# A change to a kernel

A Trainium2 kernel in raw Bass. Each change is traced through the code before it is run; then its result is given, and at the end why.

## The inputs

The reference program's inputs, by name, type and shape:

~~~text
x: float32 [3125, 256]
src: int32 [50000]
dst: int32 [50000]
edge_attr_128: float32 [50000, 128]
edge_type_8: int32 [50000]
edge_weight: float32 [50000]
node_vec1: float32 [3125, 1]
node_vec1_n2: float32 [3125, 1]
L0_gnn_W1: float32 [256, 256]
L0_gnn_al1: float32 [4, 64]
L0_gnn_ar1: float32 [4, 64]
L0_gnn_W2: float32 [256, 256]
L0_gnn_al2: float32 [4, 64]
L0_gnn_ar2: float32 [4, 64]
L1_gnn_z_in: float32 [512, 256]
L1_gnn_z_out: float32 [512, 256]
L1_gnn_W_cent: float32 [1, 256]
L1_gnn_b_cent: float32 [256]
L1_gnn_W_vor: float32 [1, 256]
L1_gnn_b_vor: float32 [256]
L1_gnn_W_sum: float32 [128, 256]
L1_gnn_b_sum: float32 [256]
L2_gnn_weight: float32 [8, 8192]
L3_gnn_c1_w1: float32 [256, 256]
L3_gnn_c1_b1: float32 [256]
L3_gnn_c1_w2: float32 [256, 256]
L3_gnn_c1_b2: float32 [256]
L3_gnn_c1_g: float32 [256]
L3_gnn_c1_b: float32 [256]
L3_gnn_bn1_g: float32 [256]
L3_gnn_bn1_b: float32 [256]
L3_gnn_c2_w1: float32 [256, 256]
L3_gnn_c2_b1: float32 [256]
L3_gnn_c2_w2: float32 [256, 256]
L3_gnn_c2_b2: float32 [256]
L3_gnn_c2_g: float32 [256]
L3_gnn_c2_b: float32 [256]
L3_gnn_bn2_g: float32 [256]
L3_gnn_bn2_b: float32 [256]
~~~

## The kernel

This version passes the check below. Parts that the changes do not touch are left out, as marked.

~~~python
# ... lines 1 to 3 stand in the diff
ALU = mybir.AluOpType
ACT = mybir.ActivationFunctionType
AX = mybir.AxisListType
F32 = mybir.dt.float32
I32 = mybir.dt.int32
BF16 = mybir.dt.bfloat16
U8 = mybir.dt.uint8
P = 128
N = 3125
E = 50000
D = 256
HEADS = 4
HD = D // HEADS
KD = D // P
AD = 128
RELS = 8
NT = -(-N // P)
NP = NT * P
EC = -(-E // P) + 1
EP = EC * P
HC = EC // 2
PAIRS = EC // 2
T = PAIRS + NT - 1
UB = PAIRS // 2
RING = 28
RELEASE = 3
TURN = 20
NHOT = 5
# ... lines 32 to 44 left out
AW = 130
ARING = 64
ALOAD = 4
GROUP = 7
GROUPS = HC // GROUP
# ... lines 50 to 55 stand in the diff
def pool_chunks(u, gat, by_row):
    return 1 if u in by_row or (u == PAIRS - 1 and not gat) else 2
class Signal:
    def __init__(self, sem):
        self.sem = sem
        self.at = 0
def gnn_program(nc, t, out):
    life = ExitStack()
    def sb(name, shape, dt=F32, scope=None):
        return (scope or life).enter_context(nc.sbuf_tensor(name, shape, dt))
    def psum(name, shape, dt=F32, scope=None):
        return (scope or life).enter_context(nc.psum_tensor(name, shape, dt))
    phase_sems = []
    def sem(name):
        phase_sems.append(nc.alloc_semaphore(name))
        return phase_sems[-1]
# ... lines 72 to 77 left out
    def dram(name, shape, dt=F32):
        return nc.dram_tensor(name, shape, dt, kind="Internal").ap()
    feat_d = dram("feat_d", [NP, D])
    mid_d = dram("mid_d", [NP, D])
    term_d = dram("term_d", [NP, D])
    rel_d = dram("rel_d", [NP * RELS, D])
    weight_d = dram("weight_d", [PAIRS, 2 * P * HEADS])
    lo_d = dram("lo_d", [2, EC, P], BF16)
# ... lines 86 to 91 stand in the diff
    ones = sb("ones", [P, P])
    lane = sb("lane", [P, P])
# ... lines 94 to 112 left out
    class Steps:
        def __init__(self, tag, scope, gat, attr=None, signals=sem, by_row=()):
# ... lines 115 to 130 left out
            for u in range(PAIRS):
                at = pair_landed[u % RING]
                at.at += 16 * pool_chunks(u, gat, by_row)
                self.landed.append(at.at)
    def gather_pairs(pool, g, table, index, ring):
        for u in range(PAIRS):
            if u >= RING:
                pool.wait_ge(g.slot_free, u - RING + 1 + RELEASE)
            for j in range(pool_chunks(u, g.gat, g.by_row)):
# ... lines 140 to 142 left out
                ).then_inc(pair_landed[u % RING].sem, 16)
    def fetch_row(eng, g, n, p, at, table, ring):
        row = bass.RuntimeValue.of_register_unchecked(at, min_val=0, max_val=(table.shape[0] - 1) * ROW)
        eng.dma_start(ring[p:p + 1, g.by_row[n] % RING, 1, 0:D].bitcast(U8),
                      table.rearrange("n f -> (n f)").bitcast(U8)[bass.ds(row, ROW)].unsqueeze(0))           .then_inc(g.rows_landed[n % 2], 16)
    def sp_gather_rows(sp, tag, g, table, index, ring):
        for n, u in enumerate(g.by_row):
# ... lines 150 to 153 left out
            for q in range(0, SP_ROWS, ROW_REGS):
                w = min(ROW_REGS, SP_ROWS - q)
                at = [sp.alloc_register(f"{tag}_at{n}_{q + k}") for k in range(w)]
# ... lines 157 to 159 left out
    def act_gather_rows(act, tag, g, table, index, ring):
        lasts = [act.alloc_register(f"{tag}_last{k}") for k in range(LASTS)]
        done = act.alloc_register(f"{tag}_done")
        for u in range(PAIRS):
# ... lines 164 to 168 left out
            act.wait_ge(pair_landed[u % RING].sem, g.landed[u])
# ... lines 170 to 174 left out
            if n < len(g.by_row):
                rest = P - SP_ROWS
                for k in range(rest * share // ROW_STEP, rest * (share + 1) // ROW_STEP):
                    p = SP_ROWS + k
                    if k % ROW_REGS == 0:
                        w = min(ROW_REGS, P - p)
                        at = [act.alloc_register(f"{tag}_at{n}_{p + x}") for x in range(w)]
                        act.reg_load(at, index[n:n + 1, p:p + w])
                    fetch_row(act, g, n, p, at[k % ROW_REGS], table, ring)
    def ready_pairs(act, tag, g, ring):
        lasts = [act.alloc_register(f"{tag}_last{k}") for k in range(RING)]
        done = act.alloc_register(f"{tag}_done")
        with act.Fori(0, PAIRS // RING) as i:
            act.reg_load(lasts, lastT[0:1, bass.ds(RING * i, RING)])
            for k in range(RING):
# ... lines 190 to 193 left out
                act.wait_ge(pair_landed[k].sem, 32 * i + g.landed[k])
                act.copy(ring[:, k, :, D:D + HEADS],
                         exC[:, bass.ds(u, 1), :, :].rearrange("p u j h -> p (u j) h"))
                for j in range(2):
                    for h in range(HEADS):
                        part_of_row = ring[:, k, j, h * HD:(h + 1) * HD]
# ... lines 200 to 206 stand in the diff
            if q < n:
                if q >= ARING // ALOAD:
                    sp.wait_ge(g.attr_done, NHOT + ALOAD * (q + 1) - ARING + NT - 1)
                at = ALOAD * q % ARING
                sp.dma_start(aring[:, at:at + ALOAD, :], rows[:, ALOAD * q:ALOAD * (q + 1), :])\
                  .then_inc(g.attr_landed[q % 4], 16)
# ... lines 213 to 218 stand in the diff
        main_tile, attr_tile, attr_slot = (dve.alloc_register(f"{tag}_{x}")
                                           for x in ("tile", "attr_tile", "attr_slot"))
        row = 32 * (2 + (g.attr or 0))
        rest = NT - 1
        def make_hot(s, k):
            dve.wait_ge(g.step_done, s + 1)
            if g.gat:
                last = dve.tensor_tensor(
                    hot[:, k % NHOT, :, :], lane[:, :].unsqueeze(1).to_broadcast([P, 2, P]),
                    dlocT[:, bass.ds(s, 1), :].rearrange("p s j -> p (s j)").unsqueeze(2)
                    .to_broadcast([P, 2, P]), ALU.is_equal)
            else:
                for j in range(2):
                    last = dve.tensor_scalar(hot[:, k % NHOT, j, :], lane[:, :],
# ... lines 233 to 242 left out
        def add_step(s, k, tile):
            dve.wait_ge(g.step_done, s + (NHOT + 1))
            dve.wait_ge(g.added, s + NHOT)
            dve.tensor_tensor(acc[:, tile, 0:g.width], acc[:, tile, 0:g.width],
                              ps[k % NHOT][:, 0:g.width], ALU.add).then_inc(g.added, 1)
        def add_attr(s, k, tile):
            dve.wait_ge(g.attr_done, s + (NHOT + 1))
            dve.wait_ge(g.attr_added, s + NHOT)
# ... lines 251 to 281 left out
    def multiply_steps(pe, tag, g, ring, hot, ps, hot_a=None, aring=None, ps_a=None):
# ... lines 283 to 286 left out
        pe.sem_inc(g.step_done, NHOT)
        pe.sem_inc(g.added, NHOT)
        if g.attr is not None:
            pe.sem_inc(g.attr_done, NHOT)
            pe.sem_inc(g.attr_added, NHOT)
        with pe.Fori(0, T // TURN) as i:
            pe.reg_load(regs, slots[row:row + 1, bass.ds(TURN * i, TURN)])
            for k in range(TURN):
                s = TURN * i + k
                if g.attr is not None:
# ... lines 297 to 301 left out
                    pe.matmul(ps_a[k % NHOT][:, 0:AW - 1], hot_a[:, k % NHOT, :],
                              aring[:, slot, 0:AW - 1], start=True, stop=True).then_inc(g.attr_done, 1)
# ... lines 304 to 310 left out
                for j in range(2):
                    last = pe.matmul(ps[k % NHOT][:, 0:g.width], hot[:, k % NHOT, j, :],
                                     ring[:, slot, j, 0:g.width], start=(j == 0), stop=(j == 1))
                last.then_inc(g.step_done, 1)
# ... lines 315 to 323 stand in the diff
    attr_pos = sb("attr_pos", [P, EC], I32, gat)
    src_f = sb("src_f", [P, EC], scope=gat)
    hi_f = sb("hi_f", [P, 2, EC], scope=gat)
    el_er = sb("el_er", [P, 2 * HEADS, NT], scope=gat)
    total = sb("total", [P, NT], scope=gat)
    ends = sb("ends", [P, NT], scope=gat)
    offset = sb("offset", [P, NT], scope=gat)
    den = sb("den", [P, NT, HEADS], scope=gat)
    col_i = sb("col_i", [32, 2], I32, gat)
    col_f = sb("col_f", [32, 2], scope=gat)
    bound = sb("bound", [32, 4], scope=gat)
    upper = sb("upper", [P, 2], scope=gat)
    edge_col = sb("edge_col", [P, 2 * HEADS], scope=gat)
    carry_p = sb("carry_p", [P, HEADS], scope=gat)
# ... lines 338 to 340 left out
    def carve(area, at, shape, dt=F32):
# ... lines 342 to 384 left out
    stage = carve(arena_flat, 0, (5, D))
# ... lines 386 to 388 left out
    prod = carve(arena_flat, 2832, (KD, D))
# ... lines 390 to 397 left out
    aring = carve(arena_flat, 0, (ARING, AW))
    hot = carve(arena_flat, ARING * AW, (NHOT, 2, P))
# ... lines 400 to 402 left out
    term_rows = term_d.rearrange("(n p) f -> n p f", p=P)
# ... lines 404 to 409 left out
    p_weight, p_attr = wide[0][:, 0, :], wide[0][:, 1, :]
# ... lines 411 to 415 left out
    s_consts, s_ready, s_src, s_srcf, s_ids, s_last_load, s_edge_rows, s_w, s_low = (
        sem(x) for x in ("constants_int", "constants_ready", "src_load", "src_floats", "ids_load", "last_load", "rows_load",
                         "projection_load", "lo_written"))
    s_x = [sem(f"x_load{k}") for k in range(5)]
# ... lines 420 to 425 stand in the diff
        sem(x) for x in ("rank_total", "rank_prefix", "attr_places", "ints", "lo_turned", "lo_copied"))
    s_stats, s_root, s_scale, s_wx, s_row, s_turn, s_turned, s_proj, s_feat = (
        sem(x) for x in ("ln0_stats", "ln0_root", "ln0_scale", "projection_ready", "row_made", "row_turned",
                         "turn_copied", "projected", "feat_copied"))
    stored = [sem(f"feat_stored{k}") for k in range(5)]
    kept = [sem(f"mid_stored{k}") for k in range(3)]
    s_mul, s_neg, s_exp, s_tab, s_ones = (
        sem(x) for x in ("rows_divided", "rows_negated", "rows_raised", "table_ready", "ones_column"))
    s_src_hot, s_dst_hot, s_abs, s_look, s_pick, s_sum = (
        [sem(f"{x}{l}") for l in range(2)]
        for x in ("src_hot", "dst_hot", "dst_apart", "looked_up", "picked", "summed"))
    lo_ready = [[sem(f"lo_ready{l}_{k}") for k in range(4)] for l in range(2)]
    s_e, s_l1, s_l2, s_tr, s_ex, s_exw, s_rows, s_xt = (
        sem(x) for x in ("scores", "edge_columns", "carries", "columns_turned", "raised", "weights_written",
                         "weight_rows", "weights_turned"))
    s_sp, s_cmp, s_tiles, s_expand, s_expanded, s_rel, s_rt, s_acol, s_abound, s_acmp, s_atile = (
        sem(x) for x in ("last_spread", "steps_cmp", "steps_tile", "steps_expand", "steps_expanded", "steps_rel",
                         "steps_turned", "attr_columns", "attr_bounds", "attr_cmp", "attr_tiles"))
    steps = [Steps(f"ga{l}", gat, True, l) for l in range(2)]
# ... lines 445 to 447 left out
    def stage_attr(sp, g):
# ... lines 449 to 451 left out
        sp.dma_start(abuf[:, k, :, 0:AD], attr_v[:, GROUP * g:GROUP * (g + 1), :]).then_inc(staged[k], 16)
# ... lines 453 to 455 left out
    def load_weights(sp, l):
        w, al, ar = weights[l]
        sp.dma_start(wx[:, :, 0:D], w.rearrange("(c p) m -> p c m", p=P)).then_inc(s_w, 16)
# ... lines 459 to 464 stand in the diff
        if l == 0:
            for g in range(BUFS):
                stage_attr(sp, GROUPS + g)
# ... lines 468 to 474 stand in the diff
            at = GROUP * g
            pool.wait_ge(staged[g % BUFS], 32 * (g // BUFS + 1))
            for k in range(GROUP):
                pool.indirect_dma_start(
                    out=attr_d, in_=abuf[:, g % BUFS, k, :], in_offset=None,
                    out_offset=bass.IndirectOffsetOnAxis(ap=attr_pos[:, at + k:at + k + 1], axis=0),
                ).then_inc(scattered[g % BUFS], 16)
    def rank_half(dve, h):
        at = h * HC
        flat, mk_flat = running.rearrange("p n j -> p (n j)"), mk.rearrange("p n j -> p (n j)")
        dve.tensor_tensor(mk, tile_no[:, :].unsqueeze(2).to_broadcast([P, NT, HC]),
                          hi_f[:, 0, at:at + HC].unsqueeze(1).to_broadcast([P, NT, HC]), ALU.is_equal)
        dve.drain()
        dve.tensor_tensor_scan(flat, ones[:, 0:1].to_broadcast([P, NT * HC]), mk_flat, 0.0, ALU.mult, ALU.add)
# ... lines 489 to 518 left out
        dve.scalar_tensor_tensor(out=attr_pos[:, at:at + HC], in0=pos_i[:, 0, :], scalar=float(HC),
                                 in1=pos[:, :], op0=ALU.mult, op1=ALU.add).then_inc(s_pos, 1)
# ... lines 521 to 525 left out
    def first_norm(dve):
# ... lines 527 to 535 left out
        dve.wait_ge(s_root, 1)
        dve.reciprocal(rstd[:, :], rstd[:, :])
        dve.drain()
        dve.scalar_tensor_tensor(out=shift[:, :], in0=mv[:, :, 0], scalar=-1.0, in1=rstd[:, :],
                                 op0=ALU.mult, op1=ALU.mult).then_inc(s_scale, 1)
    def fold_attention(dve, l):
        dve.wait_ge(s_w, 48 * (l + 1))
# ... lines 543 to 633 left out
    def spread_tables(pe):
# ... lines 635 to 643 left out
        for q in range(2):
            for b in range(2):
                for j in range(2):
                    at = (2 * b + j) * UB
# ... lines 648 to 841 left out
    def pe_look(pe, l):
        def group(c, k):
# ... lines 844 to 846 left out
            for j in range(4):
                for q in range(2):
                    at = (2 * j + q) % 4 * P
# ... lines 850 to 914 left out
    def pe_softmax(pe, l):
        for way in range(2):
# ... lines 917 to 921 left out
            pe.transpose(banks[1][:, 0:HEADS], carry[:, 2, :], ident[0:HEADS, 0:HEADS]).then_inc(s_tr, 1)
# ... lines 923 to 930 left out
    def act_softmax(act, l):
# ... lines 932 to 934 left out
        act.dma_start(weight_d.rearrange("e (q h) -> (e q) h", h=HEADS).rearrange("(p j) h -> p (j h)", p=P),
                      e[:, :, :].rearrange("p j h -> p (j h)")).then_inc(s_exw, 16)
        act.wait_ge(s_exw, 16 * (l + 1))
        act.dma_start(rows[0:UB, :, :], weight_d.rearrange("(b u) f -> u b f", b=2)).then_inc(s_rows, 16)
    s_made, s_exc = sem("tables_made"), sem("weights_in_place")
    with nc.Block() as block:
        @block.sync
        def _(sp):
            sp.dma_start(src_i, t["src"].rearrange("(p j) -> p j", p=P)).then_inc(s_src, 16)
            sp.wait_ge(s_enc_zero, 1)
            for q, name in enumerate(("cent", "ones", "vor", "ones")):
                sp.dma_start(enc_l[q:q + 1, :], t[name].unsqueeze(0)).then_inc(s_enc_in, 16)
            for q, (w, b) in enumerate((("L1_gnn_W_cent", "L1_gnn_b_cent"), ("L1_gnn_W_vor", "L1_gnn_b_vor"))):
                sp.dma_start(enc_r[2 * q:2 * q + 1, q * D:(q + 1) * D], t[w]).then_inc(s_enc_in, 16)
                sp.dma_start(enc_r[2 * q + 1:2 * q + 2, q * D:(q + 1) * D], t[b].unsqueeze(0)).then_inc(s_enc_in, 16)
# ... lines 950 to 966 left out
            for n in range(NT):
                sp.wait_ge(s_term, n + 1)
                sp.dma_start(term_rows[n, :, :], sigb[:, n % 3, 0:D]).then_inc(term_stored[n % 3], 16)
# ... lines 970 to 974 left out
            sp.wait_ge(steps[0].step_done, T + NHOT)
            sp.wait_ge(steps[0].attr_done, T + NHOT)
            load_weights(sp, 1)
# ... lines 978 to 983 stand in the diff
            pool.iota(consts_i[:, T:T + 1], pattern=[[0, 1]], base=0, channel_multiplier=1).then_inc(s_consts, 1)
            pool.memset(enc_r, 0.0).then_inc(s_enc_zero, 1)
            pool.memset(ones[:, :], 1.0)
            pool.memset(ident[:, :], 0.0)
# ... lines 988 to 990 left out
            pool.affine_select(out=ident[:, :], in_=ident[:, :], compare_op=ALU.not_equal, fill=1.0,
# ... lines 992 to 997 left out
            pool.memset(acc_a[:, :, :], 0.0).then_inc(s_ready, 1)
            for n in range(NT):
                pool.wait_ge(s_sig, n + 1)
                pool.tensor_tensor(sigb[:, n % 3, 0:D], sigb[:, n % 3, 0:D], sigb[:, n % 3, D:2 * D], ALU.add)\
                    .then_inc(s_term, 1)
# ... lines 1003 to 1014 left out
        def _(act):
            for n in range(NT):
                act.wait_ge(s_enc, n + 1)
                wait_from(act, term_stored[n % 3], 16 * (n // 3))
# ... lines 1019 to 1031 left out
        def _(dve):
# ... lines 1033 to 1072 left out
            dve.wait_ge(steps[0].added, T + NHOT)
# ... lines 1074 to 1079 left out
        def _(pe):
# ... lines 1081 to 1089 left out
            for n in range(8):
                if n >= 2:
                    pe.wait_ge(s_loc, n - 1)
                pe.transpose(p_lo[n % 2][0:QC, 0:P], low_f[:, n // 4, (n % 4) * QC:(n % 4 + 1) * QC],
                             ident[:, :]).then_inc(s_lot, 1)
# ... lines 1095 to 1099 left out
            multiply_steps(pe, "ga0", steps[0], ring, hot, ps, hot_a, aring, ps_a)
# ... lines 1101 to 1103 left out
            multiply_steps(pe, "ga1", steps[1], ring, hot, ps, hot_a, aring, ps_a)
    end_phase()
    gat.close()
    end_phase()
    gat.close()
    X = sb("X", [P, NT, D])
    HB = sb("HB", [P, NT, D])
    def middle():
        s_in = [sem(f"mid_load{c}") for c in range(6)]
# ... lines 1113 to 1127 stand in the diff
        NST = 4
# ... lines 1129 to 1136 stand in the diff
            eps = sb("mid_eps", [P, 1], scope=scope)
            deg_f = sb("mid_deg_f", [P, 2, NT], scope=scope)
            deg_i = sb("mid_deg_i", [P, 2, NT], I32, scope)
            st = sb("mid_stats", [P, 2, 3, 6], scope=scope)
# ... lines 1141 to 1147 stand in the diff
            p_attr = [psum(f"mid_p_attr{k}", [P, 512], scope=scope) for k in range(2)]
            p_turn = [psum(f"mid_p_turn{k}", [P, 512], scope=scope) for k in range(2)]
            p_rel = [psum(f"mid_p_rel{k}", [P, 512], scope=scope) for k in range(4)]
# ... lines 1151 to 1176 stand in the diff
                    for b in range(8):
                        here = b % 4 * SUB
                        sp.dma_start(blocks[here:here + SUB, b // 4, :, here:here + SUB], w[b])\
# ... lines 1180 to 1186 stand in the diff
                          .then_inc(s_rst[n % NST], 16)
                    for k in range(NST):
                        sp.wait_ge(s_rst[k], 16 * len(range(k, NT, NST)))
                @block.gpsimd
# ... lines 1191 to 1217 stand in the diff
                        for g in range(2):
                            if n:
# ... lines 1220 to 1244 stand in the diff
                            if n >= 2:
                                pe.wait_ge(s_htc, n - 1)
                            for c in range(KD):
# ... lines 1248 to 1256 stand in the diff
                        c, g = q // 2, q % 2
# ... lines 1258 to 1265 stand in the diff
                                act.wait_ge(s_norm, i - 1)
                            act.activation(neg[:, i % 3, :], acc[:, i, 0:D], ACT.Relu, scale=-1.0)\
                               .then_inc(s_neg, 1)
                        if 2 <= i < NT + 4:
                            act.wait_ge(s_norm, i - 1)
                            act.activation(root[:, i % 3, :], mom[:, i % 3, :, 1], ACT.Ln, bias=eps[:, 0:1])\
                               .then_inc(s_ln, 1)
                        if i < NT:
                            act.wait_ge(s_neg, i + 1)
                            act.activation(neg[:, i % 3, :], neg[:, i % 3, :], ACT.Exp, scale=-1.0)\
                               .then_inc(s_exp, 1)
                        if 2 <= i < NT + 4:
                            act.wait_ge(s_ln, i - 1)
                            act.activation(root[:, i % 3, :], root[:, i % 3, :], ACT.Exp, scale=-0.5)\
                               .then_inc(s_root, 1)
# ... lines 1281 to 1286 left out
                        if 2 <= i < NT + 4:
                            act.wait_ge(s_shift, i - 1)
                        n = i - 2
                        if 0 <= n < NT:
                            act.activation(HB[:, n, :], X[:, n, :], ACT.Relu, bias=move[:, i % 3, 0:1],
                                           scale=root[:, i % 3, 0:1]).then_inc(s_h, 1)
                        n = i - 4
                        if 0 <= n < NT:
                            if n >= 3:
                                act.wait_ge(s_ht, n - 2)
                            act.activation(h2[:, n % 3, :], X[:, n, :], ACT.Relu, bias=move[:, i % 3, 1:2],
                                           scale=root[:, i % 3, 1:2]).then_inc(s_h2, 1)
                        n = i - 6
# ... lines 1300 to 1305 stand in the diff
                    dve.tensor_scalar(deg_f[:, 1, :], acc_a[:, :, AD], 511.0, None, ALU.min)
                    dve.tensor_scalar(den[:, :, :], acc[:, :, D:D + HEADS], 0.5, None, ALU.max)
                    dve.memset(mom[:, :, :, :], 1.0)
                    dve.memset(eps[:, :], LN_EPS)
                    dve.drain()
                    dve.tensor_copy(deg_i[:, :, :], deg_f[:, :, :]).then_inc(s_deg, 1)
# ... lines 1312 to 1317 stand in the diff
                            if i in loaded:
                                dve.wait_ge(s_in[loaded[i]], 16)
                            for h in range(HEADS):
                                cols = slice(h * HD, (h + 1) * HD)
                                last = dve.scalar_tensor_tensor(
                                    out=acc[:, i, cols], in0=acc[:, i, cols], scalar=den[:, i, h:h + 1],
                                    in1=HB[:, i, cols], op0=ALU.mult, op1=ALU.add)
                            last.then_inc(s_att, 1)
# ... lines 1326 to 1328 left out
                            last = dve.bn_aggr(mom[:, i % 3, 1, :], st[:, 1, second % 3, :])
                        if 2 <= i < NT + 4:
# ... lines 1331 to 1340 stand in the diff
                        dve.drain()
                        n = i - 1
                        if 0 <= n < NT:
# ... lines 1344 to 1359 stand in the diff
                        if 0 <= n < NT:
                            dve.wait_ge(s_ht, n + 1)
                            if n >= 2:
                                dve.wait_ge(s_rel, 4 * (n - 1))
                            dve.tensor_copy(ht[:, n % 2, :], p_turn[n % 2][:, 0:D]).then_inc(s_htc, 1)
                        dve.drain()
                        n = i - 1
                        if 0 <= n < NT:
# ... lines 1368 to 1375 stand in the diff
                                                     in1=root[:, i % 3, :], op0=ALU.mult, op1=ALU.mult)\
                               .then_inc(s_shift, 1)
                        dve.drain()
# ... lines 1379 to 1384 stand in the diff
    end_phase()
    def tail():
        convs = ("c1", "c2")
        CH = [(4 * r, min(4 * r + 4, NT)) for r in range(-(-NT // 4))]
# ... lines 1389 to 1406 stand in the diff
        bsc = sb("t_bsc", [P, KD, 2])
        ps = [psum(f"t_ps{k}", [P, 512]) for k in range(NHOT)]
# ... lines 1409 to 1420 left out
        s_rows, s_row_at = sem("t_row_edges"), sem("t_row_at")
        s_w, s_eps, s_var, s_root, s_shift, s_norm, s_ht, s_htc, s_zero = (
            sem(x) for x in ("t_weights", "t_eps_set", "t_moments", "t_roots", "t_shifts", "t_normed", "t_turned",
                             "t_turn_copied", "t_zeroed"))
        s_proj, s_bias, s_relu = (sem(x) for x in ("t_projected", "t_biased", "t_rectified"))
        stored = [sem(f"t_stored{k}") for k in range(5)]
        s_at, s_ata, s_atd, s_p, s_g, s_coef, s_sqrt, s_n1, s_n2 = (
            [sem(f"t_{tag}_{x}") for tag in convs]
            for x in ("turned", "even_copied", "odd_copied", "convolved", "evicted", "coefs", "sqrt", "normed",
                      "normed_again"))
        s_back, s_sum, s_out, s_outp = (sem(x) for x in ("t_back", "t_out_sum", "t_out_ready", "t_out_ready_odd"))
        s_rect = sem("t_out_rectified")
        s_fin = [sem(f"t_out_stored{k}") for k in range(5)]
# ... lines 1434 to 1436 left out
        def sp_store_feat(sp, z):
            for n in range(NT):
                sp.wait_ge(s_relu, NT * z + n + 1)
                sp.dma_start(feat_rows[n, :, :], stage[:, n % 5, :]).then_inc(stored[n % 5], 16)
        def act_rectify(act, z, n):
            act.wait_ge(s_bias, NT * z + n + 1)
            act.activation(stage[:, n % 5, :], stage[:, n % 5, :], ACT.Relu).then_inc(s_relu, 1)
        def dve_bias(dve, z, n):
            dve.wait_ge(s_proj, NT * z + n + 1)
            wait_from(dve, stored[n % 5], 16 * (5 * z + n // 5))
            dve.tensor_tensor(stage[:, n % 5, :], p_proj[n % 4][:, 0:D], b1[:, z, :], ALU.add).then_inc(s_bias, 1)
# ... lines 1448 to 1452 left out
        def group_of(n):
            return next(g for g, (a, b) in enumerate(LN_GROUPS) if a <= n < b)
        def dve_normalise(dve):
            def roots(g):
                a, b = LN_GROUPS[g]
                dve.wait_ge(s_root, g + 1)
                dve.reciprocal(rstd[:, a:b], rstd[:, a:b])
                dve.drain()
                dve.scalar_tensor_tensor(out=shift[:, a:b], in0=mv[:, a:b, 0], scalar=-1.0, in1=rstd[:, a:b],
                                         op0=ALU.mult, op1=ALU.mult).then_inc(s_shift, 1)
# ... lines 1463 to 1476 left out
        def act_normalise(act):
            for j in range(NT + 5):
                for g, (a, b) in enumerate(LN_GROUPS):
                    if j == (0, 1, 4, 9)[g]:
                        act.wait_ge(s_var, g + 1)
                        act.activation(rstd[:, a:b], mv[:, a:b, 1], ACT.Sqrt, bias=eps[:, 0:1]).then_inc(s_root, 1)
                if j < NT:
                    act.wait_ge(s_shift, group_of(j) + 1)
# ... lines 1485 to 1505 left out
        def pe_convolve(pe, z):
            def turn_pair(q):
# ... lines 1508 to 1510 left out
                for n in range(a0, a1):
                    for c in range(KD):
                        at = c * 2 * P + (n - a0) * P
# ... lines 1514 to 1755 left out
~~~

## The check

Each version is built for the chip and then run in the instruction-level simulator with its race detector on. The run must end, and the outputs must be finite and agree with the reference within bounds. A version can fail by a data race, a semaphore race, a deadlock, NaN or inf, wrong values, a read of memory that it has not written, or a refusal by the build. The simulator fills memory that was never written with NaN and refuses most reads of bytes that still belong to an earlier tile.

## Change 1, to the kernel above

~~~diff
--- before.py
+++ after.py
@@ -1,3 +1,4 @@
+import math
 from contextlib import ExitStack
 import concourse.bass as bass
 from concourse import mybir
@@ -50,6 +51,10 @@
 BUFS = 3
 LOOKS = EC // 4
 ARENA = 10240
+MASKS = EC * 2 * NT // 4
+SHARED = MASKS + EC * HEADS
+TERM_FROM = 16
+AHEAD = 14
 assert HC == PAIRS and HC + NT - 1 == T and HC % GROUP == 0 and HC % ALOAD == 0 and EC % 4 == 0
 assert (2 * PAIRS - 1) * P >= E
 assert PAIRS % RING == 0 and T % TURN == 0 and UB <= P and ARING >= NT - 1 + 2 * ALOAD
@@ -86,6 +91,8 @@
     attr_d = dram("attr_d", [2 * HC * P, AW])
     acc = sb("acc", [P, NT, W_GAT])
     acc_a = sb("acc_a", [P, NT, AW - 1])
+    shared = sb("shared", [P, SHARED])
+    term = shared[:, 0:NT * D].rearrange("p (n f) -> p n f", n=NT)
     ident = sb("ident", [P, P])
     before = sb("before", [P, P])
     upto = sb("upto", [P, P])
@@ -200,7 +207,7 @@
                         last = act.activation(part_of_row, part_of_row, ACT.Copy,
                                               scale=exC[:, bass.ds(u, 1), j, h])
                 last.then_inc(g.pair_ready, 1)
-    def load_sorted_attr(sp, g, half, aring):
+    def load_sorted_attr(sp, g, half, aring, between=None):
         rows = attr_d[half * HC * P:(half + 1) * HC * P, :].rearrange("(p c) f -> p c f", p=P)
         n = HC // ALOAD
         for q in range(n + 1):
@@ -213,6 +220,8 @@
             if q:
                 sp.wait_ge(g.attr_landed[(q - 1) % 4], 16 * ((q - 1) // 4 + 1))
                 sp.sem_inc(g.attr_ready, ALOAD)
+            if between is not None:
+                between(q)
         sp.sem_inc(g.attr_ready, NT)
     def add_steps(dve, tag, g, hot, ps, acc, hot_a=None, aring=None, ps_a=None):
         regs = [dve.alloc_register(f"{tag}_tiles{k}") for k in range(TURN)]
@@ -315,9 +324,9 @@
     gat = ExitStack()
     ring = sb("ring", [P, RING, 2, W_GAT], scope=gat)
     arena = sb("arena", [P, ARENA], scope=gat)
-    masks = sb("masks", [P, EC * 2 * NT], U8, gat)
-    mask = masks[:, :].rearrange("p (j n) -> p j n", j=EC)
-    e = sb("e", [P, EC, HEADS], scope=gat)
+    masks = shared[:, 0:MASKS].bitcast(U8)
+    mask = masks.rearrange("p (j n) -> p j n", j=EC)
+    e = shared[:, MASKS:SHARED].rearrange("p (j h) -> p j h", j=EC)
     abuf = sb("abuf", [P, BUFS, GROUP, AW], scope=gat)
     reset_b = sb("reset_b", [P, EC], scope=gat)
     reset_e = sb("reset_e", [P, EC], scope=gat)
@@ -420,6 +429,7 @@
     s_enc_zero, s_enc_in, s_enc, s_sig, s_term = (
         sem(x) for x in ("enc_zeroed", "enc_load", "encoded", "sigmoids", "terms_added"))
     term_stored = [sem(f"term_stored{k}") for k in range(3)]
+    s_back = [sem(f"terms_back{k}") for k in range(5)]
     staged = [sem(f"staged{k}") for k in range(BUFS)]
     scattered = [sem(f"scattered{k}") for k in range(BUFS)]
     s_total, s_prefix, s_pos, s_int, s_lot, s_loc = (
@@ -459,6 +469,15 @@
         for q, a in enumerate((al, ar)):
             sp.dma_start(aa[:, q, :], a.rearrange("h d -> (h d)").unsqueeze(0).to_broadcast([P, D]))\
               .then_inc(s_w, 16)
+    def load_terms(sp, q):
+        k = q - TERM_FROM
+        if k == 0:
+            sp.wait_ge(s_exw, 32)
+            for b in range(3):
+                sp.wait_ge(term_stored[b], 16 * len(range(b, NT, 3)))
+        if 0 <= k < 5:
+            sp.dma_start(term[:, 5 * k:5 * k + 5, :],
+                         term_d.rearrange("(n p) f -> p n f", p=P)[:, 5 * k:5 * k + 5, :]).then_inc(s_back[k], 16)
     def sp_weights(sp, l, first):
         for g in range(first, GROUPS):
             stage_attr(sp, GROUPS * l + g)
@@ -468,7 +487,7 @@
         sp.wait_ge(s_sum[l], LOOKS + 2)
         for k in range(BUFS):
             sp.wait_ge(scattered[k], 16 * GROUP * len(range(k, GROUPS * (l + 1), BUFS)))
-        load_sorted_attr(sp, steps[l], l, aring)
+        load_sorted_attr(sp, steps[l], l, aring, between=(lambda q: load_terms(sp, q)) if l else None)
     def pool_scatter(pool, l):
         pool.wait_ge(s_pos, l + 1)
         for g in range(GROUPS * l, GROUPS * (l + 1)):
@@ -978,6 +997,8 @@
             sp_weights(sp, 1, BUFS)
             for k in range(3):
                 sp.wait_ge(kept[k], 16 * (9 if k == 0 else 8))
+            for k in range(5):
+                sp.wait_ge(s_back[k], 16)
         @block.gpsimd
         def _(pool):
             pool.iota(consts_i[:, 0:T], pattern=[[1, T]], base=0, channel_multiplier=0)
@@ -1113,15 +1134,15 @@
         s_inx = [sem(f"mid_load_x{c}") for c in range(6)]
         s_w, s_b, s_zero, s_deg, s_blocks = (
             sem(x) for x in ("mid_weights", "mid_bias", "mid_zero", "mid_degrees", "mid_blocks"))
-        s_term = [sem(f"mid_terms{k}") for k in range(6)]
         s_zin = [sem(f"mid_z_in{k}") for k in range(6)]
         s_zout = [sem(f"mid_z_out{k}") for k in range(6)]
-        s_att, s_neg, s_exp, s_norm, s_ln, s_root, s_shift, s_h, s_used, s_h2 = (
+        s_att, s_neg, s_exp, s_norm, s_ln, s_root, s_shift, s_h, s_h2 = (
             sem(x) for x in ("mid_att", "mid_neg", "mid_exp", "mid_moments", "mid_logs", "mid_roots", "mid_shifts",
-                             "mid_first", "mid_terms_used", "mid_second"))
-        s_at, s_atc, s_sum, s_u, s_ht, s_htc, s_rel, s_rc = (
+                             "mid_first", "mid_second"))
+        s_at, s_atc, s_sum, s_u, s_ht, s_htc, s_rel = (
             sem(x) for x in ("mid_attr_turned", "mid_attr_copied", "mid_attr_projected", "mid_sum_taken",
-                             "mid_turned", "mid_turn_copied", "mid_related", "mid_rel_copied"))
+                             "mid_turned", "mid_turn_copied", "mid_related"))
+        s_rc = sem("mid_rel_copied")
         s_rst = [sem(f"mid_rel_stored{k}") for k in range(4)]
         GROUPS_OF = [(0, 1), (1, 5), (5, 10), (10, 15), (15, 20), (20, 25)]
         SUB = D // 8
@@ -1129,8 +1150,7 @@
         with ExitStack() as scope:
             den = sb("mid_den", [P, NT, HEADS], scope=scope)
             neg = sb("mid_negs", [P, 3, D], scope=scope)
-            term = sb("mid_term", [P, NT, D], scope=scope)
-            u = sb("mid_u", [P, 3, D], scope=scope)
+            u = sb("mid_u", [P, AHEAD, D], scope=scope)
             h2 = sb("mid_h2", [P, 3, D], scope=scope)
             wsum = sb("mid_wsum", [P, D], scope=scope)
             bsum = sb("mid_bsum", [P, D], scope=scope)
@@ -1141,7 +1161,7 @@
             mom = sb("mid_moments", [P, 3, 2, 2], scope=scope)
             root = sb("mid_root", [P, 3, 2], scope=scope)
             move = sb("mid_shift", [P, 3, 2], scope=scope)
-            at = sb("mid_at", [P, 2, P], scope=scope)
+            at = sb("mid_at", [P, 4, P], scope=scope)
             ht = sb("mid_ht", [P, 2, D], scope=scope)
             blocks = sb("mid_blocks", [P, KD, RELS, P], scope=scope)
             stage = sb("mid_stage", [P, NST, RELS, D], scope=scope)
@@ -1151,26 +1171,22 @@
             rel_rows = rel_d.rearrange("(n p r) f -> n p (r f)", p=P, r=RELS)
             x_rows = t["x"].rearrange("(n p) f -> p n f", p=P)
             h1_rows = mid_d.rearrange("(n p) f -> p n f", p=P)
-            term_rows = term_d.rearrange("(n p) f -> p n f", p=P)
+            early = p_attr + p_rel
+            def first_tiles(i):
+                return range(3 * i, 3 * i + 3) if i < 5 else range(0)
+            def attr_bank(k):
+                return early[k % 6] if k < 15 else p_attr[k % 2]
             def load_group(sp, c):
                 load_rows(sp, c, HB, h1_rows, s_in)
                 load_rows(sp, c, X, x_rows, s_inx)
             def load_rows(sp, c, goal, rows, landed):
                 r = slice(*GROUPS_OF[c])
                 sp.dma_start(goal[:, r, :], rows[:, r, :]).then_inc(landed[c], 16)
-            def load_terms(sp, c):
-                load_rows(sp, c, term, term_rows, s_term)
-            def group_of(n):
-                return next(c for c, (a, b) in enumerate(GROUPS_OF) if a <= n < b)
             with nc.Block() as block:
                 @block.sync
                 def _(sp):
                     load_rows(sp, 0, HB, h1_rows, s_in)
-                    load_terms(sp, 0)
                     load_rows(sp, 0, X, x_rows, s_inx)
-                    sp.dma_start(bsum[:, :], t["L1_gnn_b_sum"].unsqueeze(0).to_broadcast([P, D])).then_inc(s_b, 16)
-                    sp.dma_start(wsum[:, :], t["L1_gnn_W_sum"]).then_inc(s_w, 16)
-                    load_terms(sp, 1)
                     load_group(sp, 1)
                     sp.wait_ge(s_zero, 1)
                     w = t["L2_gnn_weight"].rearrange("r (b i o) -> b i r o", b=8, i=SUB)
@@ -1180,7 +1196,6 @@
                           .then_inc(s_blocks, 16)
                     for c in range(2, 6):
                         load_group(sp, c)
-                        load_terms(sp, c)
                     for n in range(NT):
                         sp.wait_ge(s_rc, 4 * n + 4)
                         sp.dma_start(rel_rows[n, :, :], stage[:, n % NST, :, :].rearrange("p r f -> p (r f)"))\
@@ -1191,27 +1206,21 @@
                 def _(pool):
                     pool.memset(blocks[:, :, :, :], 0.0).then_inc(s_zero, 1)
                     pool.wait_ge(s_deg, 1)
-                    for n in range(NT + 4):
+                    for n in range(NT + 2):
                         if n < NT:
-                            if n == GROUPS_OF[group_of(n)][0]:
-                                pool.wait_ge(s_term[group_of(n)], 16)
                             pool.indirect_dma_start(
                                 out=term[:, n, :], out_offset=None, in_=t["L1_gnn_z_in"], compute_op=ALU.add,
                                 in_offset=bass.IndirectOffsetOnAxis(ap=deg_i[:, 0, n:n + 1], axis=0),
                             ).then_inc(s_zin[n % 6], 16)
-                        if 1 <= n <= NT:
-                            k = n - 1
+                        if n >= 2:
+                            k = n - 2
                             pool.wait_ge(s_zin[k % 6], 16 * (k // 6 + 1))
+                            if k >= 6:
+                                pool.wait_ge(s_zout[k % 6], 16 * (k // 6))
                             pool.indirect_dma_start(
                                 out=term[:, k, :], out_offset=None, in_=t["L1_gnn_z_out"], compute_op=ALU.add,
                                 in_offset=bass.IndirectOffsetOnAxis(ap=deg_i[:, 1, k:k + 1], axis=0),
                             ).then_inc(s_zout[k % 6], 16)
-                        if n >= 4:
-                            k = n - 4
-                            pool.wait_ge(s_u, k + 1)
-                            pool.wait_ge(s_zout[k % 6], 16 * (k // 6 + 1))
-                            pool.tensor_tensor(u[:, k % 3, :], u[:, k % 3, :], term[:, k, :], ALU.add)\
-                                .then_inc(s_used, 1)
                 @block.tensor
                 def _(pe):
                     def relate(pe, n, c):
@@ -1220,25 +1229,28 @@
                                 pe.wait_ge(s_rc, 4 * (n - 1) + 2 * c + g + 1)
                             pe.matmul(p_rel[2 * c + g][:, :], ht[:, n % 2, c * P:(c + 1) * P],
                                       blocks[:, c, 4 * g:4 * g + 4, :], start=True, stop=True).then_inc(s_rel, 1)
+                    def turn_attr(k):
+                        if k >= 15:
+                            pe.wait_ge(s_u, k - 1)
+                        elif k >= 6:
+                            pe.wait_ge(s_u, k - 5)
+                        pe.transpose(attr_bank(k)[:, 0:P], acc_a[:, k, 0:P], ident[:, :]).then_inc(s_at, 1)
+                    def project_attr(k):
+                        if k == 0:
+                            pe.wait_ge(s_w, 16)
+                        pe.wait_ge(s_atc, k + 1)
+                        pe.matmul(attr_bank(k)[:, P:P + D], at[:, k % 4, :], wsum[:, :],
+                                  start=True, stop=True).then_inc(s_sum, 1)
                     for i in range(NT + 6):
-                        n = i
-                        if n < NT:
-                            if n >= 2:
-                                pe.wait_ge(s_u, n - 1)
-                            pe.transpose(p_attr[n % 2][:, 0:P], acc_a[:, n, 0:P], ident[:, :]).then_inc(s_at, 1)
-                        n = i - 1
-                        if 0 <= n < NT:
-                            if n == 0:
-                                pe.wait_ge(s_w, 16)
-                            pe.wait_ge(s_atc, n + 1)
-                            pe.matmul(p_attr[n % 2][:, P:P + D], at[:, n % 2, :], wsum[:, :],
-                                      start=True, stop=True).then_inc(s_sum, 1)
                         n = i - 5
                         if 0 <= n < NT:
                             if n == 0:
                                 pe.wait_ge(s_blocks, 128)
+                                pe.wait_ge(s_u, 15)
                             pe.wait_ge(s_htc, n + 1)
                             relate(pe, n, 0)
+                        if 15 <= i + 9 < NT:
+                            project_attr(i + 9)
                         n = i - 4
                         if 0 <= n < NT:
                             pe.wait_ge(s_h2, n + 1)
@@ -1248,9 +1260,15 @@
                                 last = pe.transpose(p_turn[n % 2][:, c * P:(c + 1) * P],
                                                     h2[:, n % 3, c * P:(c + 1) * P], ident[:, :])
                             last.then_inc(s_ht, 1)
+                        if 15 <= i + 10 < NT:
+                            turn_attr(i + 10)
                         n = i - 5
                         if 0 <= n < NT:
                             relate(pe, n, 1)
+                        for k in first_tiles(i):
+                            turn_attr(k)
+                        for k in first_tiles(i):
+                            project_attr(k)
                 @block.scalar
                 def _(act):
                     def copy_related(n, q):
@@ -1258,8 +1276,19 @@
                         act.wait_ge(s_rel, 4 * n + q + 1)
                         act.copy(stage[:, n % NST, 4 * g:4 * g + 4, c * P:(c + 1) * P],
                                  p_rel[q][:, :].rearrange("p (r o) -> p r o", r=4)).then_inc(s_rc, 1)
+                    def copy_attr(k):
+                        act.wait_ge(s_at, k + 1)
+                        if k >= 4:
+                            act.wait_ge(s_sum, k - 3)
+                        act.copy(at[:, k % 4, :], attr_bank(k)[:, 0:P]).then_inc(s_atc, 1)
+                    act.dma_start(wsum[:, :], t["L1_gnn_W_sum"]).then_inc(s_w, 16)
+                    act.dma_start(bsum[:, :], t["L1_gnn_b_sum"].unsqueeze(0).to_broadcast([P, D])).then_inc(s_b, 16)
                     act.preload_act_table_set("natural_log_exp_and_others")
+                    for k in first_tiles(0):
+                        copy_attr(k)
                     for i in range(NT + 6):
+                        if 15 <= i + 9 < NT:
+                            copy_attr(i + 9)
                         if i < NT:
                             act.wait_ge(s_att, i + 1)
                             if i >= 3:
@@ -1300,6 +1329,8 @@
                         if 0 <= n < NT:
                             for q in range(2, 4):
                                 copy_related(n, q)
+                        for k in first_tiles(i + 1):
+                            copy_attr(k)
                 @block.vector
                 def _(dve):
                     dve.tensor_scalar(deg_f[:, 0, :], in_deg[:, :], 511.0, None, ALU.min)
@@ -1312,6 +1343,13 @@
                     dve.reciprocal(den[:, :, :], den[:, :, :])
                     dve.drain()
                     loaded = {first: c for c, (first, _) in enumerate(GROUPS_OF)}
+                    def add_degrees(k):
+                        dve.wait_ge(s_sum, k + 1)
+                        if k == 0:
+                            dve.wait_ge(s_b, 16)
+                        dve.scalar_tensor_tensor(out=u[:, k % AHEAD, :], in0=bsum[:, :], scalar=acc_a[:, k, AD:AD + 1],
+                                                 in1=attr_bank(k)[:, P:P + D], op0=ALU.mult, op1=ALU.add)\
+                           .then_inc(s_u, 1)
                     for i in range(NT + 6):
                         first, second = i - 2, i - 4
                         if i < NT:
@@ -1331,10 +1369,6 @@
                             last.then_inc(s_norm, 1)
                         n = i - 1
                         if 0 <= n < NT:
-                            dve.wait_ge(s_at, n + 1)
-                            if n >= 2:
-                                dve.wait_ge(s_sum, n - 1)
-                            dve.tensor_copy(at[:, n % 2, :], p_attr[n % 2][:, 0:P]).then_inc(s_atc, 1)
                             dve.wait_ge(s_exp, n + 1)
                             dve.scalar_tensor_tensor(out=acc[:, n, 0:D], in0=neg[:, n % 3, :], scalar=-1.0,
                                                      in1=acc[:, n, 0:D], op0=ALU.add, op1=ALU.max)
@@ -1344,16 +1378,12 @@
                             if n in loaded:
                                 dve.wait_ge(s_inx[loaded[n]], 16)
                             dve.tensor_tensor(X[:, n, :], X[:, n, :], acc[:, n, 0:D], ALU.add)
-                        n = i - 2
-                        if 0 <= n < NT:
-                            dve.wait_ge(s_sum, n + 1)
-                            if n == 0:
-                                dve.wait_ge(s_b, 16)
-                            dve.scalar_tensor_tensor(out=u[:, n % 3, :], in0=bsum[:, :],
-                                                     scalar=acc_a[:, n, AD:AD + 1], in1=p_attr[n % 2][:, P:P + D],
-                                                     op0=ALU.mult, op1=ALU.add).then_inc(s_u, 1)
+                        if 15 <= i + 8 < NT:
+                            add_degrees(i + 8)
                         n = i - 3
                         if 0 <= n < NT:
+                            dve.wait_ge(s_zout[n % 6], 16 * (n // 6 + 1))
+                            dve.tensor_tensor(term[:, n, :], term[:, n, :], u[:, n % AHEAD, :], ALU.add)
                             dve.wait_ge(s_h, n + 1)
                             dve.tensor_tensor(X[:, n, :], X[:, n, :], HB[:, n, :], ALU.add)
                         n = i - 5
@@ -1368,8 +1398,7 @@
                             dve.bn_stats(st[:, 0, n % 3, :], X[:, n, :])
                         n = i - 3
                         if 0 <= n < NT:
-                            dve.wait_ge(s_used, n + 1)
-                            dve.tensor_tensor(X[:, n, :], X[:, n, :], u[:, n % 3, :], ALU.add)
+                            dve.tensor_tensor(X[:, n, :], X[:, n, :], term[:, n, :], ALU.add)
                         if 2 <= i < NT + 4:
                             dve.wait_ge(s_root, i - 1)
                             dve.scalar_tensor_tensor(out=move[:, i % 3, :], in0=mom[:, i % 3, :, 0], scalar=-1.0,
@@ -1379,6 +1408,8 @@
                         n = i - 3
                         if 0 <= n < NT:
                             dve.bn_stats(st[:, 1, n % 3, :], X[:, n, :])
+                        for k in first_tiles(i):
+                            add_degrees(k)
                         dve.drain()
                     dve.memset(acc[:, :, 0:D], 0.0)
     middle()
@@ -1389,18 +1420,24 @@
         NR = len(CH)
         WIDTHS = [min(N, b * P) - a * P for a, b in CH]
         ring = sb("t_ring", [P, RING, 2, D])
-        hot = sb("t_hot", [P, NHOT, 2, P])
+        used = [0]
+        def small(*shape):
+            at = used[0]
+            used[0] += math.prod(shape)
+            names = " ".join("abc"[:len(shape)])
+            return shared[:, at:used[0]].rearrange(f"p ({names}) -> p {names}", **dict(zip("abc", shape)))
+        hot = small(NHOT, 2, P)
         ring_flat = ring[:, :, :, :].rearrange("p r j f -> p (r j f)")
         AT = ring_flat[:, 0:KD * NP].rearrange("p (c n) -> p c n", c=KD)
         G = ring_flat[:, KD * NP:2 * KD * NP].rearrange("p (c n) -> p c n", c=KD)
-        W1 = sb("t_w1", [P, 2, KD, D])
-        W2 = sb("t_w2", [P, 2, KD, D])
+        W1 = small(2, KD, D)
+        W2 = small(2, KD, D)
         b1 = sb("t_b1", [P, 2, D])
         b2 = sb("t_b2", [P, 2, KD])
         gb = sb("t_gb", [P, 2, 2, 2, KD])
         eps = sb("t_eps", [P, 2])
-        ht = sb("t_ht", [P, 4, D])
-        stage = sb("t_stage", [P, 5, D])
+        ht = small(4, D)
+        stage = small(5, D)
         tmp = sb("t_tmp", [P, 6, D])
         bn = sb("t_bn", [P, KD, NR, 6])
         bmv = sb("t_bmv", [P, KD, 2])
~~~

### Trace

1. Hunks, in order.
 - `import math`; constants MASKS, SHARED, TERM_FROM=16, AHEAD=14.
 - New SBUF `shared`, with `term` as a view of it.
 - `load_sorted_attr` gains a `between` hook.
 - `masks` and `e` become views of `shared`.
 - Middle phase: `s_term` and `s_used` go, `u` has 14 slots, `at` has 4, and `attr_bank` uses p_attr and p_rel banks.
 - Middle loads: term loads are removed and wsum/bsum move to the ACT queue.
 - Pool: z_out accumulation lags by 2, and the pool add is removed.
 - PE: `turn_attr`/`project_attr` are placed at the end of early iterations or ten/nine tiles ahead.
 - ACT: `copy_attr` replaces the DVE copy.
 - DVE: `add_degrees`, and term += u.
 - Tail: hot, W1, W2, ht and stage are carved from `shared`.

2. Sizes of `shared`. EC = 391+1 = 392, NT = 25, HC = 196. MASKS = 392*50/4 = 4900 words, and SHARED = 4900+1568 = 6468. `term` needs 25*256 = 6400, which fits. The bitcast of 4900 fp32 gives 19600 bytes = EC*2*NT. The tail carves 1280+1024+1024+1024+1280 = 5632 words, below 6468, with shapes equal to the old ones.

3. Space. In the middle phase the change is +25872 (shared) -25600 (term) +11264 (u) +1024 (at) = +12560 bytes per partition. The persistent tensors of lines 94 to 112 are left out, so the total cannot be formed. The printed ones sum to about 187 KB against the roughly 208 KiB usable that the Trainium skill's SBUF page gives. Nothing printed shows an overflow.

4. Does `load_terms` overwrite live `e` or `masks`? It runs for l=1 at q=16..20, groups 0..4. At k=0, `sp.wait_ge(s_exw, 32)` requires both DMAs out of `e` to have landed. The scores that use the masks should come before `e`; their code is left out. `term_stored[b]` is awaited at 16*9, 16*8 and 16*8, matching 25 stores over three slots, so the DRAM read is ordered after the writes. The end of the sync block waits 16 on each `s_back`. Does q=16 stall the sync queue against its producer? The preceding `attr_done` wait asks for 5+68-64+24 = 33, which only steps being multiplied can reach; `s_exw` is raised by the softmax before that. No cycle is visible there.

5. Pool accumulation. For k, z_out waits for `s_zin[k % 6]` at 16*(k//6+1). At n=k+2, z_in for k+6 has not been issued, so no other DMA can fill that count. z_out k>=6 waits for its slot's previous full count. DVE's `dve.wait_ge(s_zout[n % 6], 16 * (n // 6 + 1))` is therefore exact, and the two accumulates on one tile are separated by a completion wait, as the DMA page demands.

6. `u` slots. Tiles 0..14 are written at the ends of DVE iterations 0..4. Tile 14 takes slot 0 at the end of i=4, while u[0] was read at i=3. Tile 15 takes slot 1 at i=7; u[1] was read at i=4. At i=16, tile 24 takes slot 10, whose tile 10 was read at i=13. `term += u` at n=i-3 is followed by a drain before `X += term`. No overwrite occurs.

7. PSUM banks. Tile 6 reuses bank 0 after `s_u >= 1`. Tile 14 uses p_rel[0] after `s_u >= 9`, covering tile 8. Tile 15 uses p_attr[1] after `s_u >= 14`, covering tile 13. Tile 16 waits 15, covering tile 12. `relate(0)` waits `s_u >= 15`, so p_rel is free by then. Projection waits for `s_atc`, so the ACT read ends before PE writes the bank. The banks are held apart.

8. Can the three in-order queues progress through iterations 0 to 4? PE at iteration i first does `n = i - 4` with `pe.wait_ge(s_h2, n + 1)`, and only at the end `for k in first_tiles(i): turn_attr(k)`. ACT copies tiles 0..2 before its loop, and at the end of iteration i copies `first_tiles(i + 1)`.
 - PE i=0 turns 0,1,2 (s_at=3) and projects after ACT's initial copies.
 - ACT end of i=0 copies 3,4,5 and needs s_at 4..6: PE i=1, which has no h2 wait. Copy 4 needs s_sum>=1, met.
 - ACT end of i=1 copies 6,7,8: PE i=2 needs s_u 1..3, given at the end of DVE i=0.
 - ACT end of i=2 copies 9,10,11: PE i=3 needs s_u 4..6, given at the end of DVE i=1. After it s_at=12.
 - ACT end of i=3 copies 12,13,14. `copy_attr(12)` waits `s_at >= 13`.

9. Who raises s_at to 13? Only `turn_attr(12)`, in `first_tiles(4)` = 12..14, at the end of PE i=4. The lookahead call `15 <= i + 10` starts only at i=5, which is later. PE i=4 comes before that to n=0 and executes `pe.wait_ge(s_h2, 1)`.

10. Who raises s_h2 to 1? The ACT line `act.activation(h2[:, n % 3, :], ...).then_inc(s_h2, 1)` under `n = i - 4` with n=0, so ACT i=4. ACT reaches i=4 only after the end of i=3, which contains `copy_attr(12)`. The loop `for k in first_tiles(i + 1): copy_attr(k)` sits at the level of the iteration body, after `copy_related`, so it does run at i=3. The cycle is closed: ACT (end of i=3) waits on PE (end of i=4), and PE (middle of i=4) waits on ACT (i=4).

11. Could reordering help? The ScalarE queue is strict FIFO, and PE pulls only LDWEIGHTS ahead, never a transpose past a semaphore wait. Could s_h2 be raised in left-out lines? Lines 1281 to 1286 are not printed, but the only printed increment is the h2 activation, whose value is needed for tile 0. DVE is no way out: it raises neither s_at nor s_h2, and itself stalls at i=4 on `s_exp >= 4`/`s_sum >= 13` or an ACT product of i=4.

12. wsum and bsum are loaded on ACT's queue before use, with `s_w >= 16` on PE and `s_b >= 16` on DVE. The DVE add has one PSUM input, which is legal. The tail carving is only reached after the hang.

13. Weighing. The wait cycle between ACT and PE in the middle phase holds on every schedule. The unformed space sum is only possible, and no race or wrong value was found before that point. The forecast is that the run stops in the middle phase with ACT waiting for s_at 13 and PE waiting for s_h2 1.

Verdict before the run: it deadlocks (chance of passing: 3 in 100).

### Result

The version deadlocked.

~~~text
DeadlockException: Deadlock detected!
simulate(): machine quiescent with 28 timeline(s) still parked — deadlock:
  Core 0: ACT waits for PE, PE waits for ACT.
  The program has branches, so an instruction said to be still to come may never run.
  Core 0: ACT is stuck at I-17424 (EventSemaphore, just before kernel.py:1283): mid_attr_turned (Sem166) is 12 and must be >= 13. 
~~~

## Trying a fix

Steps 8 to 10 found this cycle. The message's ACT wait, `mid_attr_turned` at 12 with 13 needed, is `copy_attr(12)` at the end of ACT iteration 3; PE waits for `s_h2` from ACT iteration 4. Each copy batch must move behind its own iteration's `s_h2`.

~~~diff
--- before.py
+++ after.py
@@ -1285,6 +1285,4 @@
                     act.dma_start(bsum[:, :], t["L1_gnn_b_sum"].unsqueeze(0).to_broadcast([P, D])).then_inc(s_b, 16)
                     act.preload_act_table_set("natural_log_exp_and_others")
-                    for k in first_tiles(0):
-                        copy_attr(k)
                     for i in range(NT + 6):
                         if 15 <= i + 9 < NT:
@@ -1330,5 +1328,5 @@
                             for q in range(2, 4):
                                 copy_related(n, q)
-                        for k in first_tiles(i + 1):
+                        for k in first_tiles(i):
                             copy_attr(k)
                 @block.vector
~~~

In iterations 0 to 4 ACT now copies at its end, as PE turns and DVE adds. PE reaches `turn_attr(12)` after ACT 4 raises `s_h2`; its `s_u` waits need only earlier DVE iterations. `copy_attr(14)` needs `s_sum` 11, met by PE 3. Tile 15 is copied at ACT 6 as before. Space and counts stay as they were. The left-out lines and phases not yet run, the tail above all, carry the remaining risk. Chance of passing: 80 in 100.

The patched version passed the check.

The run confirms that the program now ends and that every comparison holds; the patched version was not run on a chip. The patch cures the fault and gives up ACT's copies one iteration ahead. "Each copy batch must move" is too strong: the batch of tiles 12 to 14 closes the cycle, and moving PE's turns before its `s_h2` wait would also break it. No run tested moving one batch alone.

## Why change 1 failed

The deciding rule comes from the code: each engine passes its own waits in program order, so work placed after a wait cannot supply what the other engine needs before it answers that wait.

Before the change, PE transposed tile i at the top of iteration i, ahead of its `s_h2` wait, and DVE made the copy one iteration later. ACT had no wait on `s_at`; the only transposes it waited for were those of `h2`, by `s_ht`.

A chip would hang too (not run). The Trainium skill's hang page lists unsatisfiable semaphore waits as a cause.

The trace in hindsight. The forecast before the run was right, and by the real cause; steps 8 to 10 decided it.

Step 11 is false where it says DVE "stalls at i=4 on `s_exp >= 4`/`s_sum >= 13`". ACT's iteration 3 already raises `s_exp` to 4, and the `s_sum >= 13` wait lies further on. The first printed wait at i = 4 that ACT cannot meet is `s_root >= 3`, so only the step's last alternative, an ACT product of i = 4, holds. The cycle is unaffected.

The space doubt of step 3 is settled for the build, since the program was built and simulated. Step 4 assumed left-out code for the readers of the masks; the hang came in a later phase, and the patched version keeps those lines and passes.

To carry over. When per-tile work is moved ahead as a batch inside software-pipelined loops on several in-order engines, list for each handshake the iteration and the place within it on both sides. Then check that the producer does not sit behind a wait that the consumer answers, directly or through another engine, only after its own wait for that producer, be it later in the same iteration or in a later one.
